# A change to a kernel

A Trainium2 kernel in raw Bass. Each change is traced through the code before it is run; then its result is given, and at the end why.

## The inputs

From the reference program:

~~~python
kernel_name = 'mk_gnn_resnorm_d1_gnn_r8_8e77fd'
~~~

The reference program's inputs, by name, type and shape:

~~~text
x: float32 [12500, 128]
src: int32 [412500]
dst: int32 [412500]
edge_attr_64: float32 [412500, 64]
L0_gnn_Wn: float32 [128, 128]
L0_gnn_bn: float32 [128]
L0_gnn_Wq: float32 [128, 128]
L0_gnn_bq: float32 [128]
L0_gnn_Wk: float32 [128, 128]
L0_gnn_bk: float32 [128]
L0_gnn_Wv: float32 [128, 128]
L0_gnn_bv: float32 [128]
L0_gnn_We: float32 [64, 128]
L0_gnn_be: float32 [128]
L0_gnn_A1: float32 [384, 128]
L0_gnn_b1: float32 [128]
L0_gnn_A2: float32 [128, 8]
L0_gnn_b2: float32 [8]
L0_gnn_gamma: float32 [128]
L0_gnn_beta: float32 [128]
~~~

## The kernel

This version passes the check below. Parts that the changes do not touch are left out, as marked.

~~~python
from contextlib import ExitStack
import numpy as np
import concourse.bass as bass
from concourse import mybir
F32 = mybir.dt.float32
BF16 = mybir.dt.bfloat16
I32 = mybir.dt.int32
ALU = mybir.AluOpType
ACT = mybir.ActivationFunctionType
AX_X = mybir.AxisListType.X
RED = bass.bass_isa.ReduceOp
P = 128
GROUP = 512
TILES = GROUP // P
PAIR = 2 * GROUP
PT = PAIR // P
CHUNK = 4
WIDE = 3
EXTRA = 1
QUAD = 4
SLOPE = 0.2
EPS = 1e-5
MORE = 256
KEY = 8192.0
OUT_MORE = P
BLOCK_LAG = 3
XA = 3
FIRST_PAIRS = 3
FIRST = 2 * FIRST_PAIRS
TURN_PAIRS = 4
RING = 2 * TURN_PAIRS
SRC_RING = 4
def largest_divisor(n, most):
    return max(d for d in range(1, most + 1) if n % d == 0)
def over_pairs(eng, pairs, blocks, pair_step, node_step):
    for q in range(FIRST_PAIRS):
        pair_step(q, q % 2, q // 2, None, 0)
    total = (pairs - FIRST_PAIRS) // TURN_PAIRS
    assert total * TURN_PAIRS + FIRST_PAIRS == pairs
    halves = TURN_PAIRS // 2
    with_nodes = -(-(blocks + BLOCK_LAG) // halves)
    peel = -(-BLOCK_LAG // halves)
    full = blocks // halves
    assert total > with_nodes + 1 and full > peel
    def iteration(i, nodes):
        for u in range(TURN_PAIRS):
            n = FIRST_PAIRS + u
            pair_step(n + TURN_PAIRS * i, n % 2, n // 2 + halves * i, u, i)
            if nodes:
                node_step(halves * i + u // 2, u % 2)
    for i in range(peel):
        iteration(i, True)
    with eng.Fori(peel, full) as i:
        iteration(i, True)
    for i in range(full, with_nodes):
        iteration(i, True)
    with eng.Fori(with_nodes, total - 1) as i:
        iteration(i, False)
    iteration(total - 1, False)
def wait(eng, sem, value):
    if not isinstance(value, int) or value > 0:
        eng.wait_ge(sem, value)
def build(nc, x_rows, x_blocks, x_chunks, edges, src_first, src_ring, dst_pairs, dst_spans, src_tiles, dst_tiles, wqT, wkT, weT, wv, wn,
          bn, bq, bk, bv, be, A1, b1, A2, b2, gamma, beta, out, n_edges):
    n_pad, D = x_rows.shape
    H = A2.shape[1]
    DE = weT.shape[1]
    pairs = edges.shape[0]
    groups = 2 * pairs
    tiles = PT * pairs
    blocks = n_pad // P
    chunks = blocks // CHUNK
    CW = CHUNK * P
    assert chunks * CW == n_pad and D == P and 2 * DE == P and tiles < KEY and blocks <= MORE
    info_parts = P
    info_cols = dst_spans.shape[1] // GROUP
    turns = (pairs - FIRST_PAIRS) // TURN_PAIRS
    assert info_parts * info_cols >= groups and turns * TURN_PAIRS + FIRST_PAIRS == pairs
    assert (turns - SRC_RING) % SRC_RING == 0 and info_cols + 8 < chunks
    key_parts = largest_divisor(tiles, P)
    key_cols = tiles // key_parts
    pq_dram = nc.dram_tensor("pq_dram", (n_pad, D), F32).ap()
    y_dram = nc.dram_tensor("y_dram", (n_pad + P, D), F32).ap()
    span_dram = nc.dram_tensor("span_dram", (info_parts * info_cols, 2), I32).ap()
    with ExitStack() as ctx:
        def sb(name, shape, dt):
            return ctx.enter_context(nc.sbuf_tensor(name, shape, dt))
        def ps(name, shape, dt):
            return ctx.enter_context(nc.psum_tensor(name, shape, dt))
        def sem(name):
            return ctx.enter_context(nc.semaphore(name))
        pk = sb("pk", [P, blocks + EXTRA, 3, P], BF16)
        xa = sb("xa", [P, XA, CW], F32)
        pk_rest = sb("pk_rest", [P, WIDE, CW], F32)
# ... lines 95 to 107 left out
        w_fold = sb("w_fold", [P, 4, P], F32)
# ... lines 109 to 112 left out
        ident = sb("ident", [P, P], F32)
        before = sb("before", [P, P], F32)
# ... lines 115 to 117 left out
        info = sb("info", [1, groups, 4], I32)
        edge = sb("edge", [P, 2, GROUP], F32)
        dst_b = sb("dst_b", [P, 2, PAIR], I32)
        src_0 = sb("src_0", [P, FIRST * TILES], I32)
        src_i = sb("src_i", [P, SRC_RING, RING * TILES], I32)
        rows_0 = sb("rows_0", [P, FIRST, TILES, P], F32)
        rows = sb("rows", [P, RING, TILES, P], F32)
        onehot = sb("onehot", [P, 2, GROUP], BF16)
        extra = sb("extra", [P, EXTRA, GROUP], BF16)
        sloped = sb("sloped", [P, 2, GROUP], F32)
        hidden = sb("hidden", [P, QUAD, GROUP], F32)
# ... lines 129 to 154 left out
        span_row = score[0:1, 0:2 * groups].bitcast(I32).rearrange("a (g c) -> a g c", c=2)
        rounds_f = score[0:1, 2 * groups:3 * groups]
        sums_f = score[0:1, 3 * groups:4 * groups]
        zeros_f = hidden[0:1, :, :].rearrange("a h n -> a (h n)")[:, 0:groups]
        pq_sb = rows[:, 0:WIDE, :, :]
        nonzero = rows[:, :, :, :].rearrange("p r k n -> p (r k n)").bitcast(BF16)[:, 0:tiles]
        seg_words = xa[:, :, :].rearrange("p s n -> p (s n)")
        seg_x, seg_w, seg_s, seg_t, seg_o, seg_y, seg_xs = (seg_words[:, i * P:(i + 1) * P] for i in range(7))
        seg_row = seg_words[:, 7 * P:8 * P].bitcast(I32)
        banks = ps("banks", [P, 8, 512], F32)
        pre = [banks[:, i, :] for i in range(QUAD)]
        heads = [banks[:, 4 + i, :] for i in range(2)]
        turned = banks[:, 6, :]
        node_ps = banks[:, 7, :]
        wide = [banks[:, 2 * i:2 * i + 2, :].rearrange("p b (j t d) -> p (b j) t d", j=2, t=2) for i in range(WIDE)]
        fold_ps, bias_ps = banks[:, 6, :], banks[:, 7, 0:1]
        s_weights = sem("weights_loaded")
        s_passed = sem("passed")
# ... lines 173 to 186 left out
        s_pk_hi = sem("pk_high_made")
        s_pk_rest = sem("pk_rest_made")
        s_pk_mid = sem("pk_mid_made")
        s_pk_lo = sem("pk_low_made")
# ... lines 191 to 193 left out
        s_y_init = sem("rows_behind_y_written")
        s_edge = [sem(f"edges_loaded{i}") for i in range(2)]
        s_dst = [sem(f"dst_loaded{i}") for i in range(2)]
        s_src_0 = sem("first_src_loaded")
        s_src = [sem(f"src_loaded{i}") for i in range(SRC_RING)]
        s_rows_0 = [sem(f"first_rows_gathered{i}") for i in range(FIRST)]
        s_rows = [sem(f"rows_gathered{i}") for i in range(RING)]
        s_added = sem("rows_added")
        s_pq = sem("source_products_copied")
        s_pq_out = [sem(f"source_products_stored{i}") for i in range(WIDE)]
# ... lines 204 to 254 left out
        EDGE_WEIGHTS, NODE_WEIGHTS = 3 + QUAD, 6
        quads = -(-pairs // 2)
        def quad_of(q, u, i):
            return q // 2 if isinstance(q, int) else (FIRST_PAIRS + u) // 2 + TURN_PAIRS // 2 * i
        def quad_slot(q, u, back):
            return ((q if u is None else FIRST_PAIRS + u) // 2 - back) % 2
        def valid(b):
            return not isinstance(b, int) or 0 <= b < blocks
        def info_of(eng, g, n, most):
            return eng.value_load(info[0:1, bass.ds(g, 1), n:n + 1].rearrange("a b c -> a (b c)"), min_val=0,
                                  max_val=most)
        def word_of(eng, g):
            return info_of(eng, g, 3, 4 * MORE * MORE - 1)
        def window_of(word, n):
            part = word & (2 * MORE - 1) if n == 0 else word >> (2 * MORE).bit_length() - 1
            return (part & (MORE - 1)).with_bounds(min_val=0, max_val=blocks - 1), part >> MORE.bit_length() - 1
        def rounds_of(eng, g):
            return info_of(eng, g, 1, blocks // EXTRA + 1), info_of(eng, g, 2, groups * (blocks // EXTRA + 1))
        def row_of(eng, t, b, s):
            eng.dma_start(t[:, :], b.rearrange("(a n) -> a n", a=1).to_broadcast([P, b.shape[0]])).then_inc(s, 16)
        SPAN_STEPS = 2 * info_cols + 5
        halves = (0, tiles // 2), (tiles // 2, tiles)
        MADE = 7
        block = ctx.enter_context(nc.Block())
        @block.sync
        def _(sp):
            sp.dma_start(w_in[:, 0, :], wqT).then_inc(s_first, 16)
            sp.dma_start(a1_in[:, :, :], A1.rearrange("(c p) n -> p c n", p=P)).then_inc(s_first, 16)
            sp.dma_start(src_0[:, :], src_first).then_inc(s_src_0, 16)
            def src_load(m, slot):
                sp.dma_start(src_i[:, slot, :], src_ring[bass.ds(m, 1), :, :].rearrange("a p n -> (a p) n")).then_inc(
                    s_src[slot], 16)
            def products_out(c):
                sp.wait_ge(s_pq, c + 1)
                sp.dma_start(pq_dram[c * CW:(c + 1) * CW, :].rearrange("(j p) d -> p j d", p=P),
                             pq_sb[:, c % WIDE, :, :]).then_inc(s_pq_out[c % WIDE], 16)
            def table_step(c):
                wait(sp, s_table, c - XA + 1)
                sp.dma_start(xa[:, c % XA, :], x_chunks[c, :, :]).then_inc(s_xa[c % XA], 16)
                if c >= XA:
                    products_out(c - XA)
                if c == 1:
                    sp.dma_start(span_in, dst_spans).then_inc(s_span_in, 16)
                if c == info_cols + 4:
                    sp.wait_ge(s_span, SPAN_STEPS)
                    sp.dma_start(span_dram.rearrange("(p g) c -> p (g c)", p=info_parts),
                                 spans[:, 6:8, :].rearrange("p a b -> p (a b)")).then_inc(s_span_out, 16)
                if c == info_cols + 6:
                    sp.wait_ge(s_span_out, 16)
                    sp.dma_start(span_row, span_dram[0:groups, :].rearrange("(a g) c -> a g c", a=1)).then_inc(
                        s_span_row, 16)
            for c in range(chunks):
                table_step(c)
            for c in range(chunks - XA, chunks):
                products_out(c)
            for m in range(SRC_RING - 1):
                src_load(m, m)
            sp.dma_start(wv_sb[:, :], wv).then_inc(s_late, 16)
            sp.dma_start(wn_sb[:, :], wn).then_inc(s_late, 16)
            for t, b in ((bv_row, bv), (bn_row, bn), (gamma_row, gamma), (beta_row, beta)):
                row_of(sp, t, b, s_late)
            def pair_step(q, slot, turn):
                wait(sp, s_hidden, 2 * q - 3)
                sp.dma_start(dst_b[:, slot, :],
                             dst_pairs[bass.ds(q, 1), :].to_broadcast([P, PAIR])).then_inc(s_dst[slot], 16)
                wait(sp, s_edge_used, q - 1)
                sp.dma_start(edge[:, slot, :], edges[bass.ds(q, 1), :, :].rearrange("a p n -> (a p) n")).then_inc(
                    s_edge[slot], 16)
            def node_step(i, u):
                if u == 1 and valid(i):
                    wait(sp, s_node_h, i)
                    sp.dma_start(node_x[:, :], x_blocks[bass.ds(i, 1), :, :].rearrange("a p n -> (a p) n")).then_inc(
                        s_node_x, 16)
                if u == 1 and valid(i - 1):
                    wait(sp, s_node_t, 4 * (i - 1))
                    sp.dma_start(node_r[:, :],
                                 x_row_blocks[bass.ds(i - 1, 1), :, :].rearrange("a p n -> (a p) n")).then_inc(
                        s_node_r, 16)
                if u == 0 and valid(i - 2):
                    wait(sp, s_node_y, i - 1)
                    sp.dma_start(y_blocks[bass.ds(i - 2, 1), :, :].rearrange("a p n -> (a p) n"),
                                 node_y[:, :]).then_inc(s_node_y_out, 16)
                if u == 0 and valid(i - 3):
                    wait(sp, s_node_o, i - 2)
                    sp.dma_start(out_blocks[bass.ds(i - 3, 1), :, :].rearrange("a p n -> (a p) n"),
                                 node_o[:, :]).then_inc(s_node_out, 16)
            def turn(i, w, nodes):
                for u in range(TURN_PAIRS):
                    n = FIRST_PAIRS + u
                    pair_step(n + TURN_PAIRS * i, n % 2, n // 2 + TURN_PAIRS // 2 * i)
                    if nodes:
                        node_step(TURN_PAIRS // 2 * i + u // 2, u % 2)
                    if u == 2 and (not isinstance(i, int) or i + SRC_RING - 1 < turns):
                        if not isinstance(i, int) or i > 0:
                            sp.wait_ge(s_added, FIRST + RING * i)
                        src_load(i + SRC_RING - 1, (w + SRC_RING - 1) % SRC_RING)
            def four_turns(j, nodes):
                for w in range(SRC_RING):
                    turn(SRC_RING * j + w, w, nodes)
            fours = turns // SRC_RING
            with_nodes = -(-(blocks + BLOCK_LAG) // (TURN_PAIRS // 2 * SRC_RING))
            full = blocks // (TURN_PAIRS // 2 * SRC_RING)
            for q in range(FIRST_PAIRS):
                pair_step(q, q % 2, q // 2)
            four_turns(0, True)
            with sp.Fori(1, full) as j:
                four_turns(j, True)
            for j in range(full, with_nodes):
                four_turns(j, True)
            with sp.Fori(with_nodes, fours - 1) as j:
                four_turns(j, False)
            four_turns(fours - 1, False)
            sp.wait_ge(s_left, 1)
            left = sp.value_load(count_i[0:1, 0:1], min_val=1, max_val=tiles)
            with sp.Fori(0, left) as i:
# ... lines 370 to 382 left out
        def _(pool):
# ... lines 384 to 392 left out
                               pattern=[[-1, P]], channel_multiplier=1).then_inc(s_const, 1)
            pool.memset(key[:, :], 0.0).then_inc(s_const, 1)
            pool.memset(flag[:, :], 0.0).then_inc(s_const, 1)
            for c in range(chunks):
                pool.wait_ge(s_pk_mid, c + 1)
                pool.tensor_tensor(pk[:, c * CHUNK:(c + 1) * CHUNK, 2, :],
                                   pk_rest[:, c % WIDE, :].rearrange("p (j d) -> p j d", j=CHUNK),
                                   pk[:, c * CHUNK:(c + 1) * CHUNK, 1, :], ALU.subtract).then_inc(s_pk_lo, 1)
            def gather(to, at, s):
                pool.indirect_dma_start(to, None, pq_dram, bass.IndirectOffsetOnAxis(at, 0)).then_inc(s, 16)
            pool.wait_ge(s_src_0, 16)
            for n in range(WIDE):
                pool.wait_ge(s_pq_out[n], 16 * ((chunks - n + WIDE - 1) // WIDE))
            for g in range(FIRST):
                for k in range(TILES):
                    gather(rows_0[:, g, k, :], src_0[:, g * TILES + k:g * TILES + k + 1], s_rows_0[g])
            def turn(i, w, later):
                pool.wait_ge(s_src[w], 16 * (i // SRC_RING + 1) if isinstance(i, int) else later)
                for r in range(RING):
                    if not isinstance(i, int) or i > 0:
                        pool.wait_ge(s_added, FIRST + RING * i + r - RING + 1)
                        pool.sem_inc(s_passed, 1)
                    for k in range(TILES):
                        at = r * TILES + k
                        gather(rows[:, r, k, :], src_i[:, w, at:at + 1], s_rows[r])
            for w in range(SRC_RING):
                turn(w, w, None)
            with pool.Fori(1, turns // SRC_RING) as j:
                for w in range(SRC_RING):
                    turn(SRC_RING * j + w, w, 16 * j + 16)
            pool.wait_ge(s_soft, 2)
            pool.partition_all_reduce(cols[:, 1:2], cols[:, 0:1], P, RED.max).then_inc(s_max, 1)
            pool.wait_ge(s_counts, 4)
            pool.partition_all_reduce(cols[:, 7:8], cols[:, 6:7], P, RED.add).then_inc(s_counts, 1)
# ... lines 427 to 456 left out
        def _(act):
# ... lines 458 to 466 left out
                    s_weights, 16)
            def middle(c):
                act.wait_ge(s_pk_rest, c + 1)
                act.copy(pk[:, c * CHUNK:(c + 1) * CHUNK, 1, :],
                         pk_rest[:, c % WIDE, :].rearrange("p (j d) -> p j d", j=CHUNK)).then_inc(s_pk_mid, 1)
            def table_step(c):
                act.wait_ge(s_table, c + 1)
                act.copy(pk[:, c * CHUNK:(c + 1) * CHUNK, 0, :], wide[c % WIDE][:, :, 1, :]).then_inc(s_pk_hi, 1)
                if c > 0:
                    middle(c - 1)
            for c in range(chunks):
                table_step(c)
# ... lines 479 to 488 left out
            def pair_step(q, slot, turn, u, i):
                for h in range(2):
                    g = 2 * q + h
                    act.wait_ge(s_added, g + 1)
                    wait(act, s_hidden, g - 1)
                    act.activation(sloped[:, h, :], pre[2 * slot + h], ACT.Identity, bias=bias_col[:, 1:2],
                                   scale=SLOPE).then_inc(s_sloped, 1)
                if slot == 0 and (not isinstance(q, int) or q > 0):
                    heads_slope(quad_of(q, u, i) - 1, quad_slot(q, u, 1))
            def node_step(i, u):
                n, b = (1, i - 1) if u == 0 else (0, i)
                if valid(b):
                    act.wait_ge(s_node_m[n], b + 1)
                    act.activation(node_m[:, n, 2:3], node_m[:, n, 1:2], ACT.Sqrt, bias=cols[:, 12:13]).then_inc(
                        s_node_sd[n], 1)
# ... lines 504 to 517 left out
        def _(pe):
# ... lines 519 to 523 left out
            def table_step(c):
                pe.wait_ge(s_xa[c % XA], 16 * (c // XA + 1))
                if c == 0:
                    pe.wait_ge(s_folded, 1)
                wait(pe, s_pk_rest, c - WIDE + 1)
                wait(pe, s_pq, c - WIDE + 1)
                for j in range(CHUNK):
                    last = pe.matmul(wide[c % WIDE][:, j, :, :].rearrange("p t d -> p (t d)"),
                                     xa[:, c % XA, j * P:(j + 1) * P],
                                     w_fold[:, 0:2, :].rearrange("p t d -> p (t d)"), start=True, stop=True)
                last.then_inc(s_table, 1)
                if c == info_cols:
                    pe.wait_ge(s_bias, 64)
                    for n in range(3):
                        pe.matmul(bias_ps, a1_in[:, n, :], bcols[:, n:n + 1], start=(n == 0), stop=(n == 2))
                    pe.wait_ge(s_weights, 16 * EDGE_WEIGHTS)
                    pe.wait_ge(s_cast, 2)
                    pe.matmul(fold[:, 2, :], we_in[:, 0, :], a1_in[:, 2, :], start=True, stop=True)
                    pe.matmul(fold[:, 3, :], we_in[:, 1, :], a1_in[:, 2, :], start=True, stop=True).then_inc(s_fold, 1)
# ... lines 543 to 554 left out
            def score_mm(g, j, quad, slot, last=False):
                pe.wait_ge(s_hidden, g + 1)
                if j == 0:
                    wait(pe, s_head_l, quad - 1)
                pe.matmul(heads[slot], a2_wide[:, j, :], hidden[:, j, :], start=(j == 0), stop=(j == QUAD - 1 or last),
                          skip_group_check=True).then_inc(s_heads, 1)
            def heads_turn(quad):
                pe.wait_ge(s_head_l, quad + 1)
                wait(pe, s_score, quad)
                for k in range(TILES):
                    last = pe.transpose(turned[:, k * P:(k + 1) * P], head_l[:, k * P:(k + 1) * P], ident[:, :])
                last.then_inc(s_head_t, 1)
            def add_rows(q, h, slot, u, i):
                g = 2 * q + h
                if isinstance(q, int) and q < FIRST_PAIRS:
                    pe.wait_ge(s_rows_0[g], 64)
                    four = [rows_0[:, g, k, :] for k in range(TILES)]
                else:
                    pe.wait_ge(s_rows[2 * u + h], 64 * (i + 1))
                    four = [rows[:, 2 * u + h, k, :] for k in range(TILES)]
                for k in range(TILES):
                    last = pe.matmul(pre[2 * slot + h][:, k * P:(k + 1) * P], four[k], ident[:, :], is_transpose=True,
                                     start=False, stop=(k == TILES - 1), skip_group_check=True)
                last.then_inc(s_added, 1)
            def pair_step(q, slot, turn, u, i):
                for h in range(2):
                    g = 2 * q + h
                    to = pre[2 * slot + h]
                    if h == 0:
                        pe.wait_ge(s_edge[slot], 16 * (turn + 1))
                    wait(pe, s_hidden, g - QUAD + 1)
                    product = pe.matmul(to, w_fold[:, 2 + h, :], edge[:, slot, :], start=True, stop=False,
                                        skip_group_check=True)
                    if h == 1:
                        product.then_inc(s_edge_used, 1)
                    else:
                        word = word_of(pe, g)
                    first, more = window_of(word, h)
                    pe.wait_ge(s_onehot, g + 1)
                    for c in range(3):
                        last = pe.matmul(to, flat[:, bass.ds(first * (3 * P) + c * P, P)], onehot[:, h, :],
                                         start=False, stop=False, skip_group_check=True)
                    last.then_inc(s_onehot_used, 1)
                    with pe.If(more > 0):
                        n_extra, n_before = rounds_of(pe, g)
                        with pe.Fori(0, n_extra) as r:
                            pe.wait_ge(s_extra, n_before + r + 1)
                            done = (first + r * EXTRA).with_bounds(min_val=0, max_val=blocks - 1)
                            for w in range(EXTRA):
                                for c in range(3):
                                    at = done * (3 * P) + (1 + w) * 3 * P + c * P
                                    last = pe.matmul(to, flat[:, bass.ds(at, P)], extra[:, w, :],
                                                     start=False, stop=False, skip_group_check=True)
                            last.then_inc(s_extra_used, 1)
                    add_rows(q, h, slot, u, i)
                    if h == 1:
                        score_mm(2 * q, 2 * slot, quad_of(q, u, i), quad_slot(q, u, 0))
                        if slot == 1 and (not isinstance(q, int) or q > 1):
                            heads_turn(quad_of(q, u, i) - 1)
                    elif not isinstance(q, int) or q > 0:
                        back = 1 - slot
                        score_mm(2 * q - 1, 2 * (1 - slot) + 1, quad_of(q, u, i) - back, quad_slot(q, u, back))
            def node_step(i, u):
                if u == 0 and valid(i):
                    if isinstance(i, int) and i == 0:
                        pe.wait_ge(s_late, 16 * NODE_WEIGHTS)
                    pe.wait_ge(s_node_x, 16 * (i + 1))
                    wait(pe, s_node_y, i)
                    pe.matmul(node_ps[:, 0:P], node_x[:, :], wn_sb[:, :], start=True, stop=True).then_inc(s_node_h, 1)
# ... lines 624 to 645 left out
        def _(dve):
# ... lines 647 to 655 left out
            fold = fold_ps.rearrange("p (c n) -> p c n", c=4)
            dve.tensor_copy(w_fold[:, 0:2, :], fold[:, 0:2, :]).then_inc(s_folded, 1)
            sv = span_in.rearrange("p (g n) -> p g n", g=info_cols)
            def table_step(c):
                dve.wait_ge(s_pk_hi, c + 1)
                wait(dve, s_pk_lo, c - WIDE + 1)
                dve.tensor_tensor(pk_rest[:, c % WIDE, :].rearrange("p (j d) -> p j d", j=CHUNK),
                                  wide[c % WIDE][:, :, 1, :],
                                  pk[:, c * CHUNK:(c + 1) * CHUNK, 0, :], ALU.subtract).then_inc(s_pk_rest, 1)
                wait(dve, s_pq_out[c % WIDE], 16 * (c // WIDE))
                dve.tensor_copy(pq_sb[:, c % WIDE, :, :], wide[c % WIDE][:, :, 0, :]).then_inc(s_pq, 1)
                if c < info_cols:
                    if c == 0:
                        dve.wait_ge(s_span_in, 16)
                    for n, op in enumerate((ALU.min, ALU.max)):
                        dve.tensor_reduce(spans[:, n, c:c + 1], sv[:, c, :], AX_X, op).then_inc(s_span, 1)
                if c == info_cols:
                    spans_done()
                if c >= chunks - len(INFO_STEPS):
                    INFO_STEPS[c - chunks + len(INFO_STEPS)]()
# ... lines 676 to 707 left out
            def rounds_before():
                dve.wait_ge(s_info, 2)
                dve.tensor_copy(info[:, :, 0:2], span_row[:, :, :]).then_inc(s_info, 1)
                dve.tensor_tensor(info[:, :, 2], sums_f, rounds_f, ALU.subtract).then_inc(s_info, 1)
# ... lines 712 to 722 left out
            INFO_STEPS = rounds, rounds_before, words, double_words
            for c in range(chunks):
                table_step(c)
            dve.memset(pk[:, blocks:blocks + EXTRA, :, :], 0.0).then_inc(s_cast, 1)
            if n_edges % P:
                dve.tensor_scalar(cols[:, 4:5], iota_f[:, 0:1], float(n_edges % P), -0.5, ALU.is_lt,
                                  ALU.add).then_inc(s_cast, 1)
                dve.wait_ge(s_cast, 6)
                dve.tensor_scalar(cols[:, 4:5], cols[:, 4:5], 3e38, None, ALU.mult).then_inc(s_cast, 1)
                dve.wait_ge(s_cast, 7)
                dve.tensor_scalar(cols[:, 4:5], cols[:, 4:5], 2.0, None, ALU.mult).then_inc(s_cast, 1)
            dve.wait_ge(s_info, 8)
            def windows(q, slot, turn, h, word, part):
                    g = 2 * q + h
                    dst = dst_b[:, slot, h * GROUP:(h + 1) * GROUP]
                    first, more = window_of(word, part)
                    if h == 0:
                        dve.wait_ge(s_dst[slot], 16 * (turn + 1))
                    wait(dve, s_onehot_used, g - 1)
                    dve.tensor_scalar(onehot[:, h, :], dst, iota_f[:, bass.ds(first, 1)], None,
                                      ALU.is_equal).then_inc(s_onehot, 1)
                    with dve.If(more > 0):
                        n_extra, n_before = rounds_of(dve, g)
                        with dve.Fori(0, n_extra) as r:
                            dve.wait_ge(s_extra_used, n_before + r + 1)
                            done = (first + r * EXTRA).with_bounds(min_val=0, max_val=blocks - 1)
                            for w in range(EXTRA):
                                last = dve.tensor_scalar(extra[:, w, :], dst,
                                                         iota_f[:, bass.ds(done + (1 + w), 1)], None,
                                                         ALU.is_equal)
                            last.then_inc(s_extra, 1)
# ... lines 754 to 768 left out
            def pair_step(q, slot, turn, u, i):
                word = word_of(dve, 2 * q + 1)
                if not isinstance(q, int) or q > 0:
                    relu(2 * q - 1, 1, 2 * (1 - slot) + 1)
                if slot == 1 and (not isinstance(q, int) or q > 1):
                    heads_relu(quad_of(q, u, i) - 1, quad_slot(q, u, 1))
                if slot == 0 and (not isinstance(q, int) or q > 2):
                    scores(quad_of(q, u, i) - 2)
                windows(q, slot, turn, 1, word, 0)
                relu(2 * q, 0, 2 * slot)
                if not isinstance(q, int) or q < pairs - 1:
                    windows(q + 1, 1 - slot, turn + slot, 0, word, 1)
# ... lines 781 to 790 left out
            def node_step(i, u):
                if u == 0 and valid(i - 1):
                    b = i - 1
                    inverse(0, b)
                    wait(dve, s_node_o, b)
                    dve.tensor_scalar(node_t[:, :], node_y[:, :], node_m[:, 0, 0:1], node_m[:, 0, 3:4], ALU.subtract,
                                      ALU.mult).then_inc(s_node_t, 1)
                    dve.wait_ge(s_node_t, 4 * b + 1)
                    dve.tensor_tensor(node_t[:, :], node_t[:, :], gamma_row[:, :], ALU.mult).then_inc(s_node_t, 1)
                    dve.wait_ge(s_node_t, 4 * b + 2)
                    dve.tensor_tensor(node_t[:, :], node_t[:, :], beta_row[:, :], ALU.add).then_inc(s_node_t, 1)
                    dve.wait_ge(s_node_t, 4 * b + 3)
                    dve.wait_ge(s_node_r, 16 * (b + 1))
                    dve.tensor_tensor(node_t[:, :], node_t[:, :], node_r[:, :], ALU.add).then_inc(s_node_t, 1)
                    moments(1, b, node_t, lambda: dve.wait_ge(s_node_t, 4 * b + 4))
                if u == 1 and valid(i - 1):
                    b = i - 1
                    inverse(1, b)
                    wait(dve, s_node_out, 16 * b)
                    dve.tensor_scalar(node_o[:, :], node_t[:, :], node_m[:, 1, 0:1], node_m[:, 1, 3:4], ALU.subtract,
                                      ALU.mult).then_inc(s_node_o, 1)
                if u == 1 and valid(i):
                    if isinstance(i, int) and i == 0:
                        dve.wait_ge(s_late, 16 * NODE_WEIGHTS)
                    dve.wait_ge(s_node_h, i + 1)
                    wait(dve, s_node_y_out, 16 * i)
                    dve.tensor_tensor(node_y[:, :], node_ps[:, 0:P], bn_row[:, :], ALU.add).then_inc(s_node_y, 1)
                    moments(0, i, node_y, lambda: dve.wait_ge(s_node_y, i + 1))
# ... lines 819 to 867 left out
            with dve.Fori(0, left) as i:
# ... lines 869 to 900 left out
                for n, v in enumerate((seg_y, seg_x)):
# ... lines 902 to 911 left out
                    if n == 0:
# ... lines 913 to 918 left out
                        dve.tensor_tensor(seg_x[:, :], seg_x[:, :], seg_xs[:, :], ALU.add).then_inc(s_seg_ln, 1)
                        dve.wait_ge(s_seg_ln, at + 7)
                dve.wait_ge(s_seg_y_out, 16 * i + 16)
                dve.wait_ge(s_seg_out, 16 * i + 16)
_ROWS = ("x_rows", "x_blocks", "x_chunks", "edges", "src_first", "src_ring", "dst_pairs", "dst_spans", "src_tiles", "dst_tiles", "wqT", "wkT",
         "weT", "wv", "wn", "bn", "bq", "bk", "bv", "be", "A1", "b1", "A2", "b2", "gamma", "beta")
def lay_out(x, src, dst, edge_attr_64, **w):
    x, src, dst, edge_attr = (np.asarray(a) for a in (x, src, dst, edge_attr_64))
    w = {k.replace("L0_gnn_", ""): np.asarray(v) for k, v in w.items()}
    n, d = x.shape
    e, de = edge_attr.shape
    step = P * CHUNK
    chunks = -(-n // step)
    pairs = -(-e // PAIR)
    pairs += (FIRST_PAIRS - pairs) % (TURN_PAIRS * SRC_RING)
    xp = np.pad(x, ((0, chunks * step - n), (0, 0)))
    ep = np.pad(edge_attr, ((0, pairs * PAIR - e), (0, 0)))
    sp, dp = (np.pad(a, (0, pairs * PAIR - e), mode="edge") for a in (src, dst))
    arrays = {
        "x_rows": xp,
        "x_blocks": xp.reshape(chunks * CHUNK, P, d).transpose(0, 2, 1),
        "x_chunks": xp.reshape(chunks, step, d).transpose(0, 2, 1),
        "edges": ep.reshape(pairs, 2, GROUP, de).transpose(0, 1, 3, 2).reshape(pairs, 2 * de, GROUP),
        "src_first": sp[:FIRST * GROUP].reshape(FIRST * TILES, P).T,
        "src_ring": sp[FIRST * GROUP:].reshape(-1, RING * TILES, P).transpose(0, 2, 1),
        "dst_pairs": dp.reshape(pairs, PAIR),
        "dst_spans": np.pad(dp, (0, -(-2 * pairs // P) * P * GROUP - pairs * PAIR), mode="edge").reshape(P, -1),
        "src_tiles": sp.reshape(pairs * PT, P),
        "dst_tiles": dp.reshape(pairs * PT, P),
        "wqT": w["Wq"].T, "wkT": w["Wk"].T, "weT": w["We"].T, "wv": w["Wv"], "wn": w["Wn"],
        "bn": w["bn"], "bq": w["bq"], "bk": w["bk"], "bv": w["bv"], "be": w["be"], "A1": w["A1"], "b1": w["b1"],
        "A2": w["A2"], "b2": w["b2"], "gamma": w["gamma"], "beta": w["beta"],
    }
    return {k: np.ascontiguousarray(arrays[k]) for k in _ROWS}
def kernel(**inputs):
# ... lines 954 to 958 left out
    args = [nc.dram_tensor(k, a.shape, mybir.dt.from_np(a.dtype), kind="ExternalInput").ap() for k, a in arrays.items()]
    rows = arrays["in_x_rows_dram"].shape[0] + OUT_MORE
    out = nc.dram_tensor("out_0_dram", (rows, d), F32, kind="ExternalOutput").ap()
# ... lines 962 to 965 left out
~~~

## The check

Each version is built for the chip and then run in the instruction-level simulator with its race detector on. The run must end, and the outputs must be finite and agree with the reference within bounds. A version can fail by a data race, a semaphore race, a deadlock, NaN or inf, wrong values, a read of memory that it has not written, or a refusal by the build. The simulator fills memory that was never written with NaN and refuses most reads of bytes that still belong to an earlier tile.

## Change 1, to the kernel above

~~~diff
--- before.py
+++ after.py
@@ -25,42 +25,39 @@
 OUT_MORE = P
 BLOCK_LAG = 3
 XA = 3
-FIRST_PAIRS = 3
-FIRST = 2 * FIRST_PAIRS
-TURN_PAIRS = 4
+TURN_PAIRS = 8
+LAST_PAIRS = 3
 RING = 2 * TURN_PAIRS
-SRC_RING = 4
+SRC_RING = 3
 def largest_divisor(n, most):
     return max(d for d in range(1, most + 1) if n % d == 0)
 def over_pairs(eng, pairs, blocks, pair_step, node_step):
-    for q in range(FIRST_PAIRS):
-        pair_step(q, q % 2, q // 2, None, 0)
-    total = (pairs - FIRST_PAIRS) // TURN_PAIRS
-    assert total * TURN_PAIRS + FIRST_PAIRS == pairs
+    turns = pairs // TURN_PAIRS
     halves = TURN_PAIRS // 2
-    with_nodes = -(-(blocks + BLOCK_LAG) // halves)
-    peel = -(-BLOCK_LAG // halves)
-    full = blocks // halves
-    assert total > with_nodes + 1 and full > peel
+    assert turns * TURN_PAIRS + LAST_PAIRS == pairs
+    with_nodes = 1 - (-(blocks + BLOCK_LAG) // halves)
+    peel = 1 - (-BLOCK_LAG // halves)
+    full = 1 + blocks // halves
+    assert turns > with_nodes + 1 and full > peel
     def iteration(i, nodes):
         for u in range(TURN_PAIRS):
-            n = FIRST_PAIRS + u
-            pair_step(n + TURN_PAIRS * i, n % 2, n // 2 + halves * i, u, i)
+            pair_step(u + TURN_PAIRS * i, u % 2, u // 2 + halves * i, u, i)
             if nodes:
-                node_step(halves * i + u // 2, u % 2)
+                node_step(halves * (i - 1) + u // 2, u % 2)
     for i in range(peel):
-        iteration(i, True)
+        iteration(i, i > 0)
     with eng.Fori(peel, full) as i:
         iteration(i, True)
     for i in range(full, with_nodes):
         iteration(i, True)
-    with eng.Fori(with_nodes, total - 1) as i:
+    with eng.Fori(with_nodes, turns) as i:
         iteration(i, False)
-    iteration(total - 1, False)
+    for u in range(LAST_PAIRS):
+        pair_step(u + TURN_PAIRS * turns, u % 2, u // 2 + halves * turns, u, turns)
 def wait(eng, sem, value):
     if not isinstance(value, int) or value > 0:
         eng.wait_ge(sem, value)
-def build(nc, x_rows, x_blocks, x_chunks, edges, src_first, src_ring, dst_pairs, dst_spans, src_tiles, dst_tiles, wqT, wkT, weT, wv, wn,
+def build(nc, x_rows, x_blocks, x_chunks, edges, src_ring, dst_pairs, dst_spans, src_tiles, dst_tiles, wqT, wkT, weT, wv, wn,
           bn, bq, bk, bv, be, A1, b1, A2, b2, gamma, beta, out, n_edges):
     n_pad, D = x_rows.shape
     H = A2.shape[1]
@@ -74,9 +71,9 @@
     assert chunks * CW == n_pad and D == P and 2 * DE == P and tiles < KEY and blocks <= MORE
     info_parts = P
     info_cols = dst_spans.shape[1] // GROUP
-    turns = (pairs - FIRST_PAIRS) // TURN_PAIRS
-    assert info_parts * info_cols >= groups and turns * TURN_PAIRS + FIRST_PAIRS == pairs
-    assert (turns - SRC_RING) % SRC_RING == 0 and info_cols + 8 < chunks
+    turns = pairs // TURN_PAIRS
+    assert info_parts * info_cols >= groups and turns * TURN_PAIRS + LAST_PAIRS == pairs
+    assert (turns + 1) % SRC_RING == 0 and info_cols + 8 < chunks
     key_parts = largest_divisor(tiles, P)
     key_cols = tiles // key_parts
     pq_dram = nc.dram_tensor("pq_dram", (n_pad, D), F32).ap()
@@ -118,9 +115,7 @@
         info = sb("info", [1, groups, 4], I32)
         edge = sb("edge", [P, 2, GROUP], F32)
         dst_b = sb("dst_b", [P, 2, PAIR], I32)
-        src_0 = sb("src_0", [P, FIRST * TILES], I32)
         src_i = sb("src_i", [P, SRC_RING, RING * TILES], I32)
-        rows_0 = sb("rows_0", [P, FIRST, TILES, P], F32)
         rows = sb("rows", [P, RING, TILES, P], F32)
         onehot = sb("onehot", [P, 2, GROUP], BF16)
         extra = sb("extra", [P, EXTRA, GROUP], BF16)
@@ -155,8 +150,9 @@
         span_row = score[0:1, 0:2 * groups].bitcast(I32).rearrange("a (g c) -> a g c", c=2)
         rounds_f = score[0:1, 2 * groups:3 * groups]
         sums_f = score[0:1, 3 * groups:4 * groups]
-        zeros_f = hidden[0:1, :, :].rearrange("a h n -> a (h n)")[:, 0:groups]
-        pq_sb = rows[:, 0:WIDE, :, :]
+        zeros_f = sloped[0:1, :, :].rearrange("a h n -> a (h n)")[:, 0:groups]
+        pq_sb = hidden[:, 0:WIDE, :].rearrange("p w (j d) -> p w j d", j=CHUNK)
+        xt = xa[:, 0:2, :]
         nonzero = rows[:, :, :, :].rearrange("p r k n -> p (r k n)").bitcast(BF16)[:, 0:tiles]
         seg_words = xa[:, :, :].rearrange("p s n -> p (s n)")
         seg_x, seg_w, seg_s, seg_t, seg_o, seg_y, seg_xs = (seg_words[:, i * P:(i + 1) * P] for i in range(7))
@@ -194,9 +190,9 @@
         s_y_init = sem("rows_behind_y_written")
         s_edge = [sem(f"edges_loaded{i}") for i in range(2)]
         s_dst = [sem(f"dst_loaded{i}") for i in range(2)]
-        s_src_0 = sem("first_src_loaded")
         s_src = [sem(f"src_loaded{i}") for i in range(SRC_RING)]
-        s_rows_0 = [sem(f"first_rows_gathered{i}") for i in range(FIRST)]
+        s_turned_x = sem("early_rows_turned")
+        s_xt = sem("early_rows_copied")
         s_rows = [sem(f"rows_gathered{i}") for i in range(RING)]
         s_added = sem("rows_added")
         s_pq = sem("source_products_copied")
@@ -255,9 +251,9 @@
         EDGE_WEIGHTS, NODE_WEIGHTS = 3 + QUAD, 6
         quads = -(-pairs // 2)
         def quad_of(q, u, i):
-            return q // 2 if isinstance(q, int) else (FIRST_PAIRS + u) // 2 + TURN_PAIRS // 2 * i
+            return u // 2 + TURN_PAIRS // 2 * i
         def quad_slot(q, u, back):
-            return ((q if u is None else FIRST_PAIRS + u) // 2 - back) % 2
+            return (u // 2 - back) % 2
         def valid(b):
             return not isinstance(b, int) or 0 <= b < blocks
         def info_of(eng, g, n, most):
@@ -275,15 +271,18 @@
         SPAN_STEPS = 2 * info_cols + 5
         halves = (0, tiles // 2), (tiles // 2, tiles)
         MADE = 7
+        def pq_stored(eng):
+            for n in range(WIDE):
+                eng.wait_ge(s_pq_out[n], 16 * ((chunks - n + WIDE - 1) // WIDE))
         block = ctx.enter_context(nc.Block())
         @block.sync
         def _(sp):
             sp.dma_start(w_in[:, 0, :], wqT).then_inc(s_first, 16)
             sp.dma_start(a1_in[:, :, :], A1.rearrange("(c p) n -> p c n", p=P)).then_inc(s_first, 16)
-            sp.dma_start(src_0[:, :], src_first).then_inc(s_src_0, 16)
             def src_load(m, slot):
                 sp.dma_start(src_i[:, slot, :], src_ring[bass.ds(m, 1), :, :].rearrange("a p n -> (a p) n")).then_inc(
                     s_src[slot], 16)
+            src_load(0, 0)
             def products_out(c):
                 sp.wait_ge(s_pq, c + 1)
                 sp.dma_start(pq_dram[c * CW:(c + 1) * CW, :].rearrange("(j p) d -> p j d", p=P),
@@ -307,7 +306,7 @@
                 table_step(c)
             for c in range(chunks - XA, chunks):
                 products_out(c)
-            for m in range(SRC_RING - 1):
+            for m in range(1, SRC_RING):
                 src_load(m, m)
             sp.dma_start(wv_sb[:, :], wv).then_inc(s_late, 16)
             sp.dma_start(wn_sb[:, :], wn).then_inc(s_late, 16)
@@ -340,30 +339,31 @@
                                  node_o[:, :]).then_inc(s_node_out, 16)
             def turn(i, w, nodes):
                 for u in range(TURN_PAIRS):
-                    n = FIRST_PAIRS + u
-                    pair_step(n + TURN_PAIRS * i, n % 2, n // 2 + TURN_PAIRS // 2 * i)
+                    pair_step(u + TURN_PAIRS * i, u % 2, u // 2 + TURN_PAIRS // 2 * i)
                     if nodes:
-                        node_step(TURN_PAIRS // 2 * i + u // 2, u % 2)
-                    if u == 2 and (not isinstance(i, int) or i + SRC_RING - 1 < turns):
-                        if not isinstance(i, int) or i > 0:
-                            sp.wait_ge(s_added, FIRST + RING * i)
+                        node_step(TURN_PAIRS // 2 * (i - 1) + u // 2, u % 2)
+                    if u == 1 and (not isinstance(i, int) or 0 < i < turns - 1):
+                        sp.wait_ge(s_added, RING * i)
                         src_load(i + SRC_RING - 1, (w + SRC_RING - 1) % SRC_RING)
-            def four_turns(j, nodes):
+            def three_turns(j, nodes):
                 for w in range(SRC_RING):
                     turn(SRC_RING * j + w, w, nodes)
-            fours = turns // SRC_RING
-            with_nodes = -(-(blocks + BLOCK_LAG) // (TURN_PAIRS // 2 * SRC_RING))
-            full = blocks // (TURN_PAIRS // 2 * SRC_RING)
-            for q in range(FIRST_PAIRS):
-                pair_step(q, q % 2, q // 2)
-            four_turns(0, True)
+            threes = turns // SRC_RING
+            halves_of_three = TURN_PAIRS // 2 * SRC_RING
+            with_nodes = -(-(blocks + BLOCK_LAG + TURN_PAIRS // 2) // halves_of_three)
+            full = (blocks + TURN_PAIRS // 2) // halves_of_three
+            for w in range(SRC_RING):
+                turn(w, w, w > 0)
             with sp.Fori(1, full) as j:
-                four_turns(j, True)
+                three_turns(j, True)
             for j in range(full, with_nodes):
-                four_turns(j, True)
-            with sp.Fori(with_nodes, fours - 1) as j:
-                four_turns(j, False)
-            four_turns(fours - 1, False)
+                three_turns(j, True)
+            with sp.Fori(with_nodes, threes) as j:
+                three_turns(j, False)
+            for w in range(turns - SRC_RING * threes):
+                turn(SRC_RING * threes + w, w, False)
+            for u in range(LAST_PAIRS):
+                pair_step(u + TURN_PAIRS * turns, u % 2, u // 2 + TURN_PAIRS // 2 * turns)
             sp.wait_ge(s_left, 1)
             left = sp.value_load(count_i[0:1, 0:1], min_val=1, max_val=tiles)
             with sp.Fori(0, left) as i:
@@ -393,33 +393,31 @@
                                pattern=[[-1, P]], channel_multiplier=1).then_inc(s_const, 1)
             pool.memset(key[:, :], 0.0).then_inc(s_const, 1)
             pool.memset(flag[:, :], 0.0).then_inc(s_const, 1)
-            for c in range(chunks):
-                pool.wait_ge(s_pk_mid, c + 1)
-                pool.tensor_tensor(pk[:, c * CHUNK:(c + 1) * CHUNK, 2, :],
-                                   pk_rest[:, c % WIDE, :].rearrange("p (j d) -> p j d", j=CHUNK),
-                                   pk[:, c * CHUNK:(c + 1) * CHUNK, 1, :], ALU.subtract).then_inc(s_pk_lo, 1)
-            def gather(to, at, s):
-                pool.indirect_dma_start(to, None, pq_dram, bass.IndirectOffsetOnAxis(at, 0)).then_inc(s, 16)
-            pool.wait_ge(s_src_0, 16)
-            for n in range(WIDE):
-                pool.wait_ge(s_pq_out[n], 16 * ((chunks - n + WIDE - 1) // WIDE))
-            for g in range(FIRST):
+            def gather(to, source, at, s):
+                pool.indirect_dma_start(to, None, source, bass.IndirectOffsetOnAxis(at, 0)).then_inc(s, 16)
+            pool.wait_ge(s_src[0], 16)
+            for r in range(RING):
                 for k in range(TILES):
-                    gather(rows_0[:, g, k, :], src_0[:, g * TILES + k:g * TILES + k + 1], s_rows_0[g])
-            def turn(i, w, later):
+                    at = r * TILES + k
+                    gather(rows[:, r, k, :], x_rows, src_i[:, 0, at:at + 1], s_rows[r])
+            def turn(i, w, later, of=RING):
                 pool.wait_ge(s_src[w], 16 * (i // SRC_RING + 1) if isinstance(i, int) else later)
-                for r in range(RING):
-                    if not isinstance(i, int) or i > 0:
-                        pool.wait_ge(s_added, FIRST + RING * i + r - RING + 1)
-                        pool.sem_inc(s_passed, 1)
+                for r in range(of):
+                    pool.wait_ge(s_added, RING * i + r - RING + 1)
+                    pool.sem_inc(s_passed, 1)
                     for k in range(TILES):
                         at = r * TILES + k
-                        gather(rows[:, r, k, :], src_i[:, w, at:at + 1], s_rows[r])
-            for w in range(SRC_RING):
+                        gather(rows[:, r, k, :], pq_dram, src_i[:, w, at:at + 1], s_rows[r])
+            pq_stored(pool)
+            for w in range(1, SRC_RING):
                 turn(w, w, None)
-            with pool.Fori(1, turns // SRC_RING) as j:
+            threes = turns // SRC_RING
+            with pool.Fori(1, threes) as j:
                 for w in range(SRC_RING):
                     turn(SRC_RING * j + w, w, 16 * j + 16)
+            for i in range(SRC_RING * threes, turns):
+                turn(i, i % SRC_RING, None)
+            turn(turns, turns % SRC_RING, None, 2 * LAST_PAIRS)
             pool.wait_ge(s_soft, 2)
             pool.partition_all_reduce(cols[:, 1:2], cols[:, 0:1], P, RED.max).then_inc(s_max, 1)
             pool.wait_ge(s_counts, 4)
@@ -472,6 +470,8 @@
             def table_step(c):
                 act.wait_ge(s_table, c + 1)
                 act.copy(pk[:, c * CHUNK:(c + 1) * CHUNK, 0, :], wide[c % WIDE][:, :, 1, :]).then_inc(s_pk_hi, 1)
+                wait(act, s_pq_out[c % WIDE], 16 * (c // WIDE))
+                act.copy(pq_sb[:, c % WIDE, :, :], wide[c % WIDE][:, :, 0, :]).then_inc(s_pq, 1)
                 if c > 0:
                     middle(c - 1)
             for c in range(chunks):
@@ -489,6 +489,10 @@
             def pair_step(q, slot, turn, u, i):
                 for h in range(2):
                     g = 2 * q + h
+                    if isinstance(g, int) and g < RING:
+                        act.wait_ge(s_turned_x, g + 1)
+                        wait(act, s_added, g - 1)
+                        act.copy(xt[:, h, :], node_ps).then_inc(s_xt, 1)
                     act.wait_ge(s_added, g + 1)
                     wait(act, s_hidden, g - 1)
                     act.activation(sloped[:, h, :], pre[2 * slot + h], ACT.Identity, bias=bias_col[:, 1:2],
@@ -565,21 +569,28 @@
                     last = pe.transpose(turned[:, k * P:(k + 1) * P], head_l[:, k * P:(k + 1) * P], ident[:, :])
                 last.then_inc(s_head_t, 1)
             def add_rows(q, h, slot, u, i):
-                g = 2 * q + h
-                if isinstance(q, int) and q < FIRST_PAIRS:
-                    pe.wait_ge(s_rows_0[g], 64)
-                    four = [rows_0[:, g, k, :] for k in range(TILES)]
-                else:
-                    pe.wait_ge(s_rows[2 * u + h], 64 * (i + 1))
-                    four = [rows[:, 2 * u + h, k, :] for k in range(TILES)]
+                pe.wait_ge(s_rows[2 * u + h], 64 * (i + 1))
                 for k in range(TILES):
-                    last = pe.matmul(pre[2 * slot + h][:, k * P:(k + 1) * P], four[k], ident[:, :], is_transpose=True,
-                                     start=False, stop=(k == TILES - 1), skip_group_check=True)
+                    last = pe.matmul(pre[2 * slot + h][:, k * P:(k + 1) * P], rows[:, 2 * u + h, k, :], ident[:, :],
+                                     is_transpose=True, start=False, stop=(k == TILES - 1), skip_group_check=True)
                 last.then_inc(s_added, 1)
+            def turn_early(g):
+                pe.wait_ge(s_rows[g], 64)
+                wait(pe, s_xt, g)
+                for k in range(TILES):
+                    last = pe.transpose(node_ps[:, k * P:(k + 1) * P], rows[:, g, k, :], ident[:, :])
+                last.then_inc(s_turned_x, 1)
+            def add_early(g, h, slot):
+                pe.wait_ge(s_xt, g + 1)
+                pe.matmul(pre[2 * slot + h], w_fold[:, 0, :], xt[:, h, :], start=False, stop=True,
+                          skip_group_check=True).then_inc(s_added, 1)
             def pair_step(q, slot, turn, u, i):
                 for h in range(2):
                     g = 2 * q + h
                     to = pre[2 * slot + h]
+                    early = isinstance(g, int) and g < RING
+                    if early:
+                        turn_early(g)
                     if h == 0:
                         pe.wait_ge(s_edge[slot], 16 * (turn + 1))
                     wait(pe, s_hidden, g - QUAD + 1)
@@ -606,7 +617,10 @@
                                     last = pe.matmul(to, flat[:, bass.ds(at, P)], extra[:, w, :],
                                                      start=False, stop=False, skip_group_check=True)
                             last.then_inc(s_extra_used, 1)
-                    add_rows(q, h, slot, u, i)
+                    if early:
+                        add_early(g, h, slot)
+                    else:
+                        add_rows(q, h, slot, u, i)
                     if h == 1:
                         score_mm(2 * q, 2 * slot, quad_of(q, u, i), quad_slot(q, u, 0))
                         if slot == 1 and (not isinstance(q, int) or q > 1):
@@ -656,14 +670,18 @@
             fold = fold_ps.rearrange("p (c n) -> p c n", c=4)
             dve.tensor_copy(w_fold[:, 0:2, :], fold[:, 0:2, :]).then_inc(s_folded, 1)
             sv = span_in.rearrange("p (g n) -> p g n", g=info_cols)
+            def low(c):
+                dve.wait_ge(s_pk_mid, c + 1)
+                dve.tensor_tensor(pk[:, c * CHUNK:(c + 1) * CHUNK, 2, :],
+                                  pk_rest[:, c % WIDE, :].rearrange("p (j d) -> p j d", j=CHUNK),
+                                  pk[:, c * CHUNK:(c + 1) * CHUNK, 1, :], ALU.subtract).then_inc(s_pk_lo, 1)
             def table_step(c):
                 dve.wait_ge(s_pk_hi, c + 1)
-                wait(dve, s_pk_lo, c - WIDE + 1)
                 dve.tensor_tensor(pk_rest[:, c % WIDE, :].rearrange("p (j d) -> p j d", j=CHUNK),
                                   wide[c % WIDE][:, :, 1, :],
                                   pk[:, c * CHUNK:(c + 1) * CHUNK, 0, :], ALU.subtract).then_inc(s_pk_rest, 1)
-                wait(dve, s_pq_out[c % WIDE], 16 * (c // WIDE))
-                dve.tensor_copy(pq_sb[:, c % WIDE, :, :], wide[c % WIDE][:, :, 0, :]).then_inc(s_pq, 1)
+                if c > 0:
+                    low(c - 1)
                 if c < info_cols:
                     if c == 0:
                         dve.wait_ge(s_span_in, 16)
@@ -723,6 +741,7 @@
             INFO_STEPS = rounds, rounds_before, words, double_words
             for c in range(chunks):
                 table_step(c)
+            low(chunks - 1)
             dve.memset(pk[:, blocks:blocks + EXTRA, :, :], 0.0).then_inc(s_cast, 1)
             if n_edges % P:
                 dve.tensor_scalar(cols[:, 4:5], iota_f[:, 0:1], float(n_edges % P), -0.5, ALU.is_lt,
@@ -732,6 +751,7 @@
                 dve.wait_ge(s_cast, 7)
                 dve.tensor_scalar(cols[:, 4:5], cols[:, 4:5], 2.0, None, ALU.mult).then_inc(s_cast, 1)
             dve.wait_ge(s_info, 8)
+            pq_stored(dve)
             def windows(q, slot, turn, h, word, part):
                     g = 2 * q + h
                     dst = dst_b[:, slot, h * GROUP:(h + 1) * GROUP]
@@ -920,7 +940,7 @@
                         dve.wait_ge(s_seg_ln, at + 7)
                 dve.wait_ge(s_seg_y_out, 16 * i + 16)
                 dve.wait_ge(s_seg_out, 16 * i + 16)
-_ROWS = ("x_rows", "x_blocks", "x_chunks", "edges", "src_first", "src_ring", "dst_pairs", "dst_spans", "src_tiles", "dst_tiles", "wqT", "wkT",
+_ROWS = ("x_rows", "x_blocks", "x_chunks", "edges", "src_ring", "dst_pairs", "dst_spans", "src_tiles", "dst_tiles", "wqT", "wkT",
          "weT", "wv", "wn", "bn", "bq", "bk", "bv", "be", "A1", "b1", "A2", "b2", "gamma", "beta")
 def lay_out(x, src, dst, edge_attr_64, **w):
     x, src, dst, edge_attr = (np.asarray(a) for a in (x, src, dst, edge_attr_64))
@@ -930,7 +950,7 @@
     step = P * CHUNK
     chunks = -(-n // step)
     pairs = -(-e // PAIR)
-    pairs += (FIRST_PAIRS - pairs) % (TURN_PAIRS * SRC_RING)
+    pairs += (LAST_PAIRS - pairs) % TURN_PAIRS
     xp = np.pad(x, ((0, chunks * step - n), (0, 0)))
     ep = np.pad(edge_attr, ((0, pairs * PAIR - e), (0, 0)))
     sp, dp = (np.pad(a, (0, pairs * PAIR - e), mode="edge") for a in (src, dst))
@@ -939,8 +959,8 @@
         "x_blocks": xp.reshape(chunks * CHUNK, P, d).transpose(0, 2, 1),
         "x_chunks": xp.reshape(chunks, step, d).transpose(0, 2, 1),
         "edges": ep.reshape(pairs, 2, GROUP, de).transpose(0, 1, 3, 2).reshape(pairs, 2 * de, GROUP),
-        "src_first": sp[:FIRST * GROUP].reshape(FIRST * TILES, P).T,
-        "src_ring": sp[FIRST * GROUP:].reshape(-1, RING * TILES, P).transpose(0, 2, 1),
+        "src_ring": np.pad(sp, (0, -len(sp) % (RING * GROUP)), mode="edge").reshape(
+            -1, RING * TILES, P).transpose(0, 2, 1),
         "dst_pairs": dp.reshape(pairs, PAIR),
         "dst_spans": np.pad(dp, (0, -(-2 * pairs // P) * P * GROUP - pairs * PAIR), mode="edge").reshape(P, -1),
         "src_tiles": sp.reshape(pairs * PT, P),
~~~

### Trace

1. The diff, hunk by hunk.
 - Constants: `TURN_PAIRS` 4→8, `RING` 8→16, `SRC_RING` 4→3. The first three pairs go; three last pairs come. `over_pairs` shifts node work one turn later.
 - `build`: new assert `(turns + 1) % SRC_RING == 0`. `src_0` and `rows_0` go.
 - Views: `zeros_f` moves to `sloped`, `pq_sb` to `hidden[:, 0:3]`, and `xt` is `xa[:, 0:2]`.
 - Semaphores: `s_turned_x` and `s_xt` added, first-row ones removed. `quad_of`, `quad_slot` and `pq_stored` follow.
 - SP: `src_load(0, 0)` early, loads 1 and 2 after the table, turns in threes.
 - Pool: third-part subtraction removed. The first 16 groups gather from `x_rows`, the rest from `pq_dram`.
 - ACT: gains the `pq_sb` copy out of `wide`, and the `xt` copy out of `node_ps`.
 - PE: `turn_early` (bank 7) and `add_early`.
 - DVE: `low(c)` added, `pq_sb` copy removed, `pq_stored(dve)` added.
 - `lay_out`: padding and `src_ring`.

2. Turn arithmetic. Pairs are 8·turns+3. PE, ACT and DVE run turn 0 without nodes, turn 1 with blocks 0..3, then `Fori(2, 1+blocks//4)`, whose last block index is 4(blocks//4)−1. The integer tail reaches at least blocks+2, covering the lag of three. On SP, `full=(blocks+4)//12`; the largest index in its loop is 12·full−5 ≤ blocks−1, and the smallest is 8. The schedules agree. Whether turns mod 3 is 2 depends on the edge count.

3. Can a source index slot be overwritten too soon? At turn i, u=1, SP does `sp.wait_ge(s_added, RING * i)` and loads i+2 into slot (i−1)%3. At i=1 the wait is 16, so all turn-0 gathers have landed and been consumed. A middle trip i=7 loads 9 into slot 0 after 112. The last load is i=turns−2, m=turns, slot 2. `src_ring` has turns+1 entries after padding. Pool's final turn waits `s_src[2]` for 16(turns//3+1), which matches. Index bounds hold.

4. Row ring. Pool at i=1, r=0 waits `s_added` ≥ 1; at i=1, r=15, ≥ 16. PE's `add_early(g)` follows `turn_early(g)`, the reader of `rows[:, g]`. The Trainium skill states that matmuls complete in program order, so the wait covers the read. The tail, i=turns, waits for 64(turns+1), and Pool gives six ring places, matching three pairs.

5. Early path values. The table uses `xa` as stationary and `w_fold[:, 0]` as moving, giving x·W by node. `add_early` has `w_fold[:, 0]` stationary and `xt` (feature by edge) moving, giving the same product transposed. `start=False` adds to the opened group. The operands are SBUF to PSUM and legal.

6. Early path ordering. PE g waits `s_xt` ≥ g before overwriting bank 7; ACT waits `s_turned_x` ≥ g+1, and `s_added` ≥ g−1 before reusing `xt[:, h]`. For g=2, `s_added` ≥ 1 means `add_early(0)` is done. For g=15, PE waits 16 copies before it reaches turn 1, where node matmuls use bank 7. No cycle: PE's add waits for ACT's copy, which depends only on the transpose and add g−2. The old `xa` readers are earlier PE matmuls. The reader of `bias_ps`, also in bank 7, is not printed; no finding there.

7. Moved buffers. Could `hidden` be written by relu while stores still read `pq_sb`? `pq_stored(dve)` waits all stores first. ACT writes slot c%3 after `s_pq_out[c % WIDE]` reaches 16(c//3): c=3 waits 16. `zeros_f` needs groups ≤ 1024, and ACT's first `sloped` write needs `s_added`, which lies behind DVE's one-hot and thus behind the info steps. Closed for group counts to 1024.

8. `low(c)` replaces Pool's work. DVE step 1: rest(1), then low(0), waiting `s_pk_mid` ≥ 1. ACT's step 1 issues hi(1), the product copy, then `middle(0)`, waiting `s_pk_rest` ≥ 1, already met by DVE step 0. No cycle. The removed `s_pk_lo` wait guarded `pk_rest` reuse; of the reads it guarded, ACT's middle read still comes before rest(3), since low(0) waited for it. `low(chunks - 1)` finishes the set.

9. Space. `rows` grows 16384 B, `rows_0` frees 12288, `src_0` frees 96, `src_i` grows 256: +4256 B per partition. The whole total cannot be formed from the printed lines.

10. Moving the product copy to ACT. The lines are
 `act.copy(pk[...0, :], wide[c % WIDE][:, :, 1, :]).then_inc(s_pk_hi, 1)`
 `wait(act, s_pq_out[c % WIDE], 16 * (c // WIDE))`
 `act.copy(pq_sb[...], wide[c % WIDE][:, :, 0, :]).then_inc(s_pq, 1)`.
 DVE does `dve.wait_ge(s_pk_hi, c + 1)` and reads `wide[c % WIDE][:, :, 1, :]`. Is anything between ACT's second read and DVE's read?

11. Trip c=0. `wide[0]` is banks 0 and 1. Each bank holds two j blocks, each with t=0 and t=1, so t selects columns and not banks. ACT's high copy ends and `s_pk_hi` becomes 1. ACT has no wait at c=0 and goes to its 512-element read of banks 0 and 1. DVE is released by the same increment and reads 512 elements of banks 0 and 1, in all four quadrants. DVE does not wait `s_pq`, and ACT does not wait `s_pk_rest` until `middle`. Trip c=4 repeats this on banks 2 and 3; the ACT wait there is on an older store. The last chunk repeats it too.

12. Do two reads count? The bytes are disjoint and neither engine writes PSUM. The Trainium skill, PSUM page, says any two engines accessing one bank and quadrant at once collide, names ScalarE reading against VectorE reading, and says disjoint columns do not help; readers get wrong data. The old code kept both `wide` reads after the high copy on DVE's one queue, so the two engines were ordered by `s_pk_hi`; ACT's next high copy is in other banks. The change removes that order.

13. Other bank users. PE reuses `wide[c % WIDE]` only after `s_pk_rest` and `s_pq` both reach c−2, so write against read is ordered.

14. Weighing. The index ring, early path and buffer moves trace clean. The edge-count assertion was not worked out, and the total space stays unknown. The fault met first is the unordered pair on banks 0 and 1 at chunk 0, a PSUM bank conflict released by one semaphore increment. The forecast is a data race; the remaining doubt is whether the detector treats read against read as the hardware does.

Verdict before the run: it fails with a data race (chance of passing: 37 in 100).

### Result

The version failed with a data race.

~~~text
PsumBankConflict: PSUM bank conflict (core 0): DVE READ(banks) and the earlier Activation READ(banks) both use PSUM bank 0, partitions 0-31, and nothing orders them: the earlier instruction is Activation instruction #14 and engine DVE is only synchronized with Activation instructions through #13.
Prior Instruction I-3883 : ACT TensorCopy out=[dt.float32@hidden_set:[[2048, 128], [1, 512]]] in=[dt.float32@banks_set:[[4096, 128], [256, 4], [1, 128]]]  update:S[source_products_copied]++1
Current Instruction I-14684 : DVE TensorTensor wait:S[pk_high_made]>=1 out=[dt.float32@pk_rest_set:[[1536, 128], [1, 512]]] in=[dt.float32@banks_set+128:[[4096, 128], [256, 4], [1, 128]], dt.bfloat16@pk_set:[[38784, 128], [384, 4], [1, 128]]] op=AluOpType.subtract  update:S[pk_rest_made]++1
~~~

## Trying a fix

Steps 11 and 12 found it: ACT #14, I-3883, is chunk 0's product copy, while DVE I-14684 waits only `pk_high_made` >= 1, reaching #13. A repair must order both reads; making ACT wait on `s_pk_rest` restores the old order, subtraction before product, for every chunk.

~~~diff
--- before.py
+++ after.py
@@ -471,4 +471,5 @@
                 act.wait_ge(s_table, c + 1)
                 act.copy(pk[:, c * CHUNK:(c + 1) * CHUNK, 0, :], wide[c % WIDE][:, :, 1, :]).then_inc(s_pk_hi, 1)
+                act.wait_ge(s_pk_rest, c + 1)
                 wait(act, s_pq_out[c % WIDE], 16 * (c // WIDE))
                 act.copy(pq_sb[:, c % WIDE, :, :], wide[c % WIDE][:, :, 0, :]).then_inc(s_pq, 1)
~~~

ACT now reads the products only after DVE's subtraction of the same chunk. That subtraction needs the high copy already issued, and the low part before it needs an earlier `middle`, so no cycle appears. Counts and space stay unchanged. A pass is likelier than not; the doubt is a hidden second fault, chiefly bank 7, where the reader of `bias_ps` is not printed and `turn_early` now writes sooner, or unprinted waits that the shorter row ring changes. Chance of passing: 73 in 100.

The patched version passed the check.

The run confirms that ordering the product copy behind DVE's subtraction clears this race; it was not run on a chip. The patch cures the fault and gives up the overlap of that copy with the subtraction. The wait in `middle(c - 1)` is now already met. The forecast's "the shorter row ring" is false: `RING` grows from 8 to 16, and `SRC_RING` shrinks.

## Why change 1 failed

The deciding rule is on the Trainium skill's PSUM page and in the message: two engines may not use one bank and quadrant at once, reads and disjoint columns included.

In the first kernel ACT's only printed read of `wide` preceded its increment of `s_pk_hi`, and both later reads stood on DVE's queue.

On a chip the harm would come where the reads overlap: the page measured ScalarE-read against VectorE-read as an error with mostly wrong data. This kernel was not run on one.

The trace in hindsight. Steps 10 to 12 decided it, and they hold. The result settles the doubt of step 14 about read against read. Because the build went through, it also settles the edge-count assertion of step 2 and the space of step 9, whose +4256 B recounts as 16384 − 12288 − 96 + 256. Step 6 is false where it says that ACT's copy depends only on the transpose and add g−2: on ACT's queue the copy for g from 1 on also follows the activation of group g−1, which waits `s_added` ≥ g, that is add g−1, and `s_hidden` ≥ g−2. PE issues add g−1 before the transpose of g, and the patched version ran to its end, so the finding of no cycle stands. Step 6 left the `bias_ps` reader open on unprinted lines; the patched version passed with them unchanged. It also passed without the removed `s_pk_lo` wait.

To carry over. When a PSUM read moves to another engine, check that it is ordered against every other engine's access to the same bank and quadrant, reads of disjoint columns included; a semaphore raised by an earlier read on the new engine does not cover a read issued after it.
